# A change to a kernel

A Trainium2 kernel in raw Bass. Each change is traced through the code before it is run; then its result is given, and at the end why.

## The inputs

From the reference program:

~~~python
kernel_name = 'mk_gnn_preln_d4_gnn_r32_7fdc14'
~~~

The reference program's inputs, by name, type and shape:

~~~text
x: float32 [3125, 128]
src: int32 [53125]
dst: int32 [53125]
edge_type_8: int32 [53125]
edge_weight: float32 [53125]
L0_gnn_W1: float32 [128, 128]
L0_gnn_W2: float32 [128, 128]
L0_gnn_a_s: float32 [128]
L0_gnn_a_t: float32 [128]
L1_gnn_weight: float32 [4, 128, 128]
L1_gnn_w_comp: float32 [8, 4]
L1_gnn_root_weight: float32 [128, 128]
L1_gnn_bias: float32 [128]
L2_gnn_W1: float32 [128, 128]
L2_gnn_b1: float32 [128]
L2_gnn_g1: float32 [128]
L2_gnn_be1: float32 [128]
L2_gnn_W2: float32 [128, 128]
L2_gnn_b2: float32 [128]
L2_gnn_g2: float32 [128]
L2_gnn_be2: float32 [128]
L3_gnn_Wq1: float32 [128, 128]
L3_gnn_bq1: float32 [128]
L3_gnn_Wk1: float32 [128, 128]
L3_gnn_bk1: float32 [128]
L3_gnn_Wv1: float32 [128, 128]
L3_gnn_bv1: float32 [128]
L3_gnn_We1: float32 [1, 128]
L3_gnn_Ws1: float32 [128, 128]
L3_gnn_bs1: float32 [128]
L3_gnn_Wq2: float32 [128, 128]
L3_gnn_bq2: float32 [128]
L3_gnn_Wk2: float32 [128, 128]
L3_gnn_bk2: float32 [128]
L3_gnn_Wv2: float32 [128, 128]
L3_gnn_bv2: float32 [128]
L3_gnn_We2: float32 [1, 128]
L3_gnn_Ws2: float32 [128, 128]
L3_gnn_bs2: float32 [128]
~~~

## The kernel

This version passes the check below. Parts that the changes do not touch are left out, as marked.

~~~python
import concourse.bass as bass
from concourse import mybir
from contextlib import ExitStack
class Tally:
    def __init__(self, sem):
        self.sem, self.n, self.at = sem, 0, None
    def enter(self, i, per):
        self.at = (i, per, self.n)
    def leave(self, trips):
        _, per, start = self.at
        self.n, self.at = start + per * trips, None
    def leave_iteration(self):
# ... lines 13 to 19 left out
def gnn_stack_kernel(nc, A, out):
    f32, bf16, i32, u32, u8 = mybir.dt.float32, mybir.dt.bfloat16, mybir.dt.int32, mybir.dt.uint32, mybir.dt.uint8
    ALU, ACT, AX = mybir.AluOpType, mybir.ActivationFunctionType, mybir.AxisListType
    ds = bass.ds
    N, D = A["x"].shape
    E = A["src"].shape[0]
    P = 128
    TPG, GPC = 4, 8
    TPC = TPG * GPC
    NCH = -(-E // (P * TPC))
    T = NCH * TPC
    EP = T * P
    NB = 2 * -(-(N + P) // (2 * P))
    NP = NB * P
    NBK = -(-N // P)
    NV = NBK * P
    NG = NCH * GPC
    SPAN = TPG * P
    assert TPG == 4 and NG % 4 == 0
    QS = 4
    TS = 4
    RSLOTS = [24, 15, 15]
# ... lines 42 to 48 stand in the diff
    BIG = 1e30
    EPS = 1e-5
    LASTROWS = N - (N // P) * P
    FULLB = N // P
    BATCH = [(0, 2), (2, 5)] + [(b, min(b + 5, NBK)) for b in range(5, NBK, 5)]
# ... lines 54 to 58 left out
    assert NP % NCH == 0 and NCH * TPC * P - E < P and TPC * HEADS == P
    ctx = ExitStack()
    with ctx:
        ctx.enter_context(nc.allow_non_contiguous_dma(reason="columns of a few vectors, and one value for each window"))
        def sb(name, shape, dt=f32):
            return ctx.enter_context(nc.sbuf_tensor(name, shape, dt))
        def sem(name):
            return ctx.enter_context(nc.semaphore(name))
        def dram(name, shape, dt=f32):
            return nc.dram_tensor(name, shape, dt).ap()
        dpad = dram("dst_padded", (EP + 2,), i32)
        drow = dram("dst_in_window", (EP,), bf16)
        penrow_d = dram("open_tiles", (2, NCH, TPC), bf16)
        att0_d = dram("gat_rows", (NV, 132))
# ... lines 73 to 78 stand in the diff
        hT = sb("h_transposed", [P, NP])
        numS = sb("sums_transposed", [P, N + SPAN])
        extS = sb("extra_sums_transposed", [8, N + SPAN])
        numT, extT = numS[:, 0:NP], extS[:, 0:NP]
        ring = sb("gathered_rows", [P, RSLOTS[1] * TPG * 2 * D])
# ... lines 84 to 88 left out
        dstP = sb("dst_in_window_by_edge", [P, T])
        startP = sb("segment_start_by_edge", [P, T], bf16)
        ewP = sb("edge_weight_by_edge", [P, T])
        srcI = sb("src_index", [P, T], i32)
# ... lines 93 to 104 left out
        Sb = sb("edge_node_onehot", [P, SBN, TPG, P])
        prod = sb("query_key_products", [P, 2, TPG * D])
        msg = sb("messages", [P, 2, TPG, D])
        STa = sb("window_distance", [P, 2, TPG * P], bf16)
        ST = sb("node_edge_onehot", [P, 2, TPG * P])
        drow_sb = sb("dst_in_window_row", [P, 2, 2 * TPG * P], bf16)
        qwin = sb("query_window", [P, QS, TPG, 132])
# ... lines 112 to 149 left out
        small = sb("gcn_small", [P, 16])
        pads_sb = Sb[0:1, 0].rearrange("p t j -> p (t j)")[:, 0:1 + P].bitcast(i32)
        iota_pi = sb("partition_int", [P, 1], i32)
        ones_f = sb("ones", [P, P])
        headmask = sb("head_mask", [P, HEADS])
        sel_deg = M2s[0:8, :]
# ... lines 156 to 171 stand in the diff
                           for a, n in ((0, 6), (6, 2), (8, 8)))
        offsets_f = msg[0:1, 0].rearrange("p t d -> p (t d)")[:, 0:T]
        tmpA = msg[:, 1, :, :]
        tmpB = msg[:, 0, :, :]
        basisW = prod[:, 1, :].rearrange("p (b d) -> p b d", d=D)
        wqT = ST[:, 0, 0:2 * P].rearrange("p (q d) -> p q d", d=P)
        blkT = msg[:, 1, 0:2, :]
        iota_i = hrow[:, 0, :].bitcast(i32)
        dst3 = [ring[:, j * NCH * P:(j + 1) * NCH * P].rearrange("q (c p) -> q c p", p=P) for j in range(3)]
        base_col = ring[0:TPC, 3 * NCH * P:3 * NCH * P + NCH]
        penB_in = ring[0:1, 3 * NCH * P + P:3 * NCH * P + P + NCH * P // 2].bitcast(bf16).rearrange("q (c h t) -> q c h t", h=HEADS, t=TPC)
# ... lines 183 to 191 left out
        QX = [ctx.enter_context(nc.psum_tensor(f"QX{i}", [P, TPG, 256], f32)) for i in range(2)]
        NU = [ctx.enter_context(nc.psum_tensor(f"NU{i}", [P, 512], f32)) for i in range(2)]
        MID = ctx.enter_context(nc.psum_tensor("MID", [P, 512], f32))
        MTB = ctx.enter_context(nc.psum_tensor("MTB", [P, 512], f32))
        HP = [MID, MTB]
        QXf = [q[:].rearrange("p t w -> p (t w)") for q in QX]
        names = """query_pads_stored tstored0 tstored1 tstored2 tstored3 tstored4 staged_odd part_ready ext_zeroed edge_ready
# ... lines 199 to 202 left out
            k_used ex_used ex_ready rows_used
            drow_in0 drow_in1 st_ready expand_done prod_done qwe_kept
            alpha_ready xT_ready scans_ready rows_ready rowscan_ready cols_ready M_ready MT_ready am_ready
            delta_ready fac_psum ident_ready wprep_done we_ready r0_ready tab_kept rescaled gsum_done lin_used p_ready fac_ready msg_ready s_ready nu_ready nu_used factors_ready
            zeroed stats_ready sqrt_done norm_ready h_row hT_psum hT_block tab_psum staged stored0 stored1
# ... lines 208 to 214 stand in the diff
        qwin_in = [sem(f"qwin_in{g}") for g in range(QS)]
        NDL = 16 * (3 * HEADS + 3)
        NWEIGHTS = 6 + 2 * 11 + 4 + 6
        SBASE = [0, 4 * NG, 5 * NG, NG, 2 * NG, 3 * NG]
# ... lines 219 to 223 left out
        STORE, TOTAL, OF_BLOCK = [], [], []
        count = [0] * NSLOT
        for n in range(8):
            slots = min(NSLOT, 4096 // (TABW[n] * GROUPS[n][0]))
            b0, groups, of = 0, [], {}
# ... lines 229 to 239 left out
        CH = [(q, min(q + 512, NV)) for q in range(0, NV, 512)]
        NCHK = len(CH)
        def staged_rows(n, b):
            slot, b0, m, before = STORE[n][OF_BLOCK[n][b]]
            at = STAGE_AT[n] + (slot * GROUPS[n][0] + b - b0) * TABW[n]
            return stage[:, at:at + TABW[n]], slot, before
        block = ctx.enter_context(nc.Block())
        ATT = [dict(k=0, H=1, table=att0_d, width=132, win=q0_d, ww=4, v0=0),
# ... lines 248 to 253 stand in the diff
        def in_slot(s, ring_size):
            return s // ring_size + 1
        def landed(k, s):
            slot = s % RSLOTS[k]
            before = sum(-(-(NG - slot) // RSLOTS[j]) for j in range(k) if slot < RSLOTS[j])
            return 16 * TPG * (before + in_slot(s, RSLOTS[k]))
        def rows_of(a, s):
            rows = ring[:, 0:RSLOTS[a["k"]] * TPG * a["width"]].rearrange("p (t w) -> p t w", w=a["width"])
# ... lines 262 to 273 left out
        def _(sp):
# ... lines 275 to 283 left out
            for name, to in (("src", src_in.bitcast(i32)), ("edge_type_8", type_in.bitcast(i32)), ("edge_weight", ew_in)):
# ... lines 285 to 288 left out
                sp.dma_start(to[rows:rows + 1, NCH - 1, 0:E - full - rows * P],
                             A[name][full + rows * P:E].unsqueeze(0)).then_inc(S["edges_loaded"], 16)
# ... lines 291 to 298 left out
            sp.dma_start(baseI[:], dpad[1:EP + 1].rearrange("(g q) -> g q", q=P)[:, 0].unsqueeze(0)).then_inc(S["dst_loaded"], 16)
            sp.dma_start(nbI[:], dpad[0:EP].rearrange("(c q) -> c q", q=TPC * P)[:, 0].unsqueeze(0)).then_inc(S["dst_loaded"], 16)
            def store_tables(n, parts):
                for slot, b0, m, _ in STORE[n]:
                    if n == 3:
                        sp.wait_ge(S["staged"], STG[3] + (b0 + m + 1) // 2)
                        sp.wait_ge(S["staged_odd"], (b0 + m) // 2)
                    else:
                        sp.wait_ge(S["staged"], STG[n] + b0 + m)
                    at = STAGE_AT[n] + slot * GROUPS[n][0] * TABW[n]
                    rows = stage[:, at:at + m * TABW[n]].rearrange("p (b w) -> p b w", w=TABW[n])
                    for table, width, off in parts:
                        sp.dma_start(table[b0 * P:(b0 + m) * P, :].rearrange("(b p) d -> p b d", p=P),
                                     rows[:, :, off:off + width]).then_inc(S[f"tstored{slot}"], 16)
            def tables_stored(n):
                for slot in range(NSLOT):
                    sp.wait_ge(S[f"tstored{slot}"], TOTAL[n][slot])
            def attention_inputs(a):
# ... lines 317 to 329 left out
                for s in range(NG):
# ... lines 331 to 335 left out
                    for t in range(TPG):
                        sp.dma_start(qwin[:, s % QS, t, 0:a["ww"]].bitcast(u8),
                                     win[ds(bases[t], P * row)].rearrange("(p w) -> p w", w=row)).then_inc(qwin_in[s % QS], 16)
# ... lines 339 to 345 left out
            sp.wait_ge(S["stored1"], 16)
            for h in range(HEADS):
                sp.dma_start(penF_row[:, :, h, 1:TPC + 1], penrow_d[0:1]).then_inc(S["pen_loaded"], 16)
                sp.dma_start(penB_in[:, :, h, 0:TPC - 1], penrow_d[1:2, :, 0:TPC - 1]).then_inc(S["pen_loaded"], 16)
            sp.wait_ge(S["stored0"], 16)
# ... lines 351 to 359 stand in the diff
                tables_stored(QUERY[j])
                attention_inputs(ATT[1 + j])
            for b0, b1 in ((0, 6), (6, 12), (12, 18), (18, 22), (22, FULLB)):
                sp.wait_ge(S["xo_ready"], b1)
                sp.dma_start(out[b0 * P:b1 * P, :].rearrange("(b p) d -> p b d", p=P), xN[:, b0:b1, :]).then_inc(S["out_stored0"], 16)
# ... lines 365 to 368 left out
        def _(pool):
# ... lines 370 to 391 left out
            def attention_gathers(n, a):
# ... lines 393 to 395 left out
                for s in range(NG):
# ... lines 397 to 403 left out
                    for t in range(TPG):
                        pool.indirect_dma_start(
                            out=rows_of(a, s)[:, t, :], out_offset=None, in_=a["table"],
                            in_offset=bass.IndirectOffsetOnAxis(ap=srcI[:, TPG * s + t:TPG * s + t + 1].bitcast(u32), axis=0)
                        ).then_inc(gathered[s % slots], 16)
            def linear_gathers(n, p):
# ... lines 410 to 423 stand in the diff
                    m = b1 - b0
                    part = edge_part[:, b0:b1, :]
                    own.step(pool.tensor_tensor(
                        part.rearrange("p b (h d) -> p b h d", h=HEADS),
                        WeB[j][:].rearrange("p (h d) -> p h d", h=HEADS).unsqueeze(1).broadcast_to([P, m, HEADS, HD]),
                        exN2[:, b0:b1, 0:4].unsqueeze(3).broadcast_to([P, m, HEADS, HD]), ALU.mult))
                    pool.wait_ge(own.sem, own.value())
                    last = pool.tensor_tensor(part, part, brow[:, 1 + j, :].unsqueeze(1).broadcast_to([P, m, D]), ALU.add)
# ... lines 432 to 439 left out
            pool.memset(numS[:, 0:NV], 0.0).then_inc(S["zeroed"], 1)
            linear_gathers(1, LIN[0])
            pool.wait_ge(S["deg_psum"], 13)
            pool.memset(extS[:, 0:NV], 0.0).then_inc(S["ext_zeroed"], 1)
            linear_gathers(2, LIN[1])
            linear_gathers(3, LIN[2])
            pool.wait_ge(S["hT_all"], 2 * NCHK)
            pool.memset(numS[:, 0:NV], 0.0).then_inc(S["zeroed"], 1)
# ... lines 448 to 450 left out
            pool.memset(extS[:, 0:NV], 0.0).then_inc(S["ext_zeroed"], 1)
            pool.wait_ge(S["fin_psum"], 4 * NBK)
            pool.memset(numS[:, 0:NV], 0.0).then_inc(S["zeroed"], 1)
# ... lines 454 to 456 left out
        def _(act):
            own = Tally(S["act_own"])
            act.wait_ge(S["consts_ready"], 1)
            act.dma_start(dpad[0:1].unsqueeze(0), pads_sb[0:1, 0:1]).then_inc(S["pads_stored"], 16)
            act.dma_start(dpad[E + 1:EP + 2].unsqueeze(0), pads_sb[0:1, 1:EP + 2 - E]).then_inc(S["pads_stored"], 16)
# ... lines 462 to 486 left out
            act.dma_start(q0_d[NV:NP, :], fill[0:NP - NV, 0:4]).then_inc(S["query_pads_stored"], 16)
            act.dma_start(q_d[NV:NP, :], fill[0:NP - NV, 0:132]).then_inc(S["query_pads_stored"], 16)
# ... lines 489 to 491 left out
            act.copy(R0[:, D:D + 2], QXf[1][:, 3 * D:3 * D + 2]).then_inc(S["r0_ready"], 1)
            act.copy(G1T[:], QXf[1][:, D:2 * D])
            act.copy(G2T[:], QXf[1][:, 2 * D:3 * D])
            act.copy(wqT.rearrange("p a b -> p (a b)"), QXf[1][:, 512:768]).then_inc(S["wT_used"], 1)
# ... lines 496 to 501 left out
            act.copy(facs[:], neg_iota_p[:].broadcast_to([P, 2])).then_inc(S["wprep_done"], 1)
# ... lines 503 to 512 left out
            def turned(b, m):
                act.wait_ge(S["hT_psum"], NBK * m + b + 1)
                act.copy(hT[:, b * P:(b + 1) * P], HP[b % 2][:, 0:P]).then_inc(S["hT_block"], 1)
            def stage_table(b, n):
                to, slot, before = staged_rows(n, b)
                act.wait_ge(S["tab_psum"], NBK * n + b + 1)
                act.wait_ge(S[f"tstored{slot}"], before)
                if n == 0:
                    act.copy(to[:, 0:132], QXf[b % 2][:, 0:132]).then_inc(S["tab_kept"], 1)
                elif n == 1:
                    act.copy(to, QXf[b % 2][:, 0:NREL * D]).then_inc(S["staged"], 1)
                else:
                    act.activation(to, QXf[b % 2][:, 0:D], ACT.Copy, scale=dinvN[:, b:b + 1]).then_inc(S["staged"], 1)
# ... lines 526 to 536 left out
            def attention(a):
                k, b, cb, H = a["k"], att_base(a), a["k"] * NCH, a["H"]
                L3 = k > 0
                def targets(s):
                    half = s // 2 % 2
                    if s % 2 == 0:
                        act.wait_ge(S[f"drow_in{half}"], 16 * (k * (NG // 4) + s // 4 + 1))
# ... lines 544 to 548 left out
                def edge_terms(s):
                    act.wait_ge(S["expand_done"], b + s + 1)
                    if L3:
                        g = s % GPC
                        act.wait_ge(S["k_used"], (k - 1) * NG + s + 1)
                        act.copy(qwe[:, s // GPC % 2, :, TPG * g:TPG * (g + 1)].rearrange("p h t -> p t h"),
                                 QX[s % 2][:, :, D:D + HEADS]).then_inc(S["qwe_kept"], 1)
                def exponentials(c):
# ... lines 557 to 562 left out
                    act.activation(facs[0:ex, 1:2], MID[0:ex, 387:388], ACT.Exp).then_inc(S["fac_ready"], 1)
                def edge_onehots(s):
                    to = Sb[:, s % SBN]
# ... lines 566 to 574 left out
                    act.activation(to, to, ACT.Relu, bias=1.0, scale=-1.0).then_inc(S["s_ready"], 1)
# ... lines 576 to 589 left out
            act.wait_ge(S["deg_ready"], 1)
            act.activation(dinvN[:, 0:NBK], exN[:, 0:NBK, 2], ACT.Sqrt, bias=1.0).then_inc(S["deg_sqrt"], 1)
            norm_tables(1, 1)
            for j in range(13):
                act.wait_ge(S["deg_psum"], j + 1)
                act.activation(dinvT[:, j * 256:(j + 1) * 256], QXf[j % 2][:, 0:256], ACT.Sqrt, bias=1.0
                               ).then_inc(S["deg_sqrt"], 1)
            norm_tables(2, 2)
            def graph_norm(j):
                act.wait_ge(S["gsq_ready"], 2 * j + 1)
                act.activation(squares, numT[:, 0:N], ACT.Square, bias=small[:, 2:3], accum_out=small[:, 3:4]
                               ).then_inc(S["gsum_ready"], 1)
                act.wait_ge(S["gsum_psum"], 2 * j + 2)
                act.activation(small[:, 4:5], MTB[:, 1:2], ACT.Sqrt, bias=eps_t[:], scale=1.0 / (N * D)).then_inc(S["gsqrt_done"], 1)
                act.wait_ge(S["gsq_ready"], 2 * j + 2)
# ... lines 605 to 610 stand in the diff
            for q in range(NCHK):
                for b in range(CH[q][0] // P, CH[q][1] // P):
                    if b % 2 == 0:
# ... lines 614 to 619 stand in the diff
            norm_tables(3, 4)
            attention(ATT[1])
            for b in range(NBK):
                turned(b, 4)
            attention(ATT[2])
        @block.vector
        def _(dve):
            d = Tally(S["dve"])
            def then(ins):
                dve.wait_ge(d.sem, d.step(ins))
            def tt(o, x, y, op):
                return dve.tensor_tensor(o, x, y, op)
# ... lines 632 to 635 left out
            dve.tensor_scalar(ident[:], iota_j[:], small[:, 15:16], None, ALU.is_equal).then_inc(S["ident_ready"], 1)
# ... lines 637 to 645 left out
            for q in range(2):
                dve.tensor_scalar(hrow[:, q, :], ones_f[:], wecol[:, 2 + q:3 + q], None, ALU.mult)
                dve.tensor_scalar(WeH8[q][:, 4:8], headmask[:], wecol[:, q:q + 1], None, ALU.mult).then_inc(S["we_ready"], 1)
# ... lines 649 to 659 left out
            dve.tensor_copy(ewP[:], QXf[0][:, 0:T]).then_inc(S["idx_ready"], 1)
            dve.wait_ge(S["r0_ready"], 1)
            then(tt(R0[:, 130:131], R0[:, 128:129], R0[:, 129:130], ALU.add))
            dve.tensor_scalar(R0[:, 131:132], R0[:, 130:131], 0.2, None, ALU.mult).then_inc(S["r0_ready"], 1)
# ... lines 664 to 685 left out
            def kept_rows(b):
                to, slot, before = staged_rows(0, b)
                dve.wait_ge(S["tab_kept"], b + 1)
                dve.tensor_copy(wx[:, b, :], QXf[b % 2][:, 0:D])
                tt(to[:, 132:133], to[:, 130:131], to[:, 131:132], ALU.max).then_inc(S["staged"], 1)
            def stage_table(b, n):
                to, slot, before = staged_rows(n, b)
                dve.wait_ge(S["tab_psum"], NBK * n + b + 1)
                dve.wait_ge(S[f"tstored{slot}"], before)
                if n == 3:
                    dve.tensor_scalar(to, QXf[b % 2][:, 0:D], dinvN[:, b:b + 1], None, ALU.mult).then_inc(S["staged_odd"], 1)
                else:
                    j, at = (n - 4) // 2, (n - 4) % 2 * 2 * D
                    tt(to, QXf[(b + (n in QUERY)) % 2][:, 0:TABW[n]], bq[j][:, at:at + TABW[n]], ALU.add).then_inc(S["staged"], 1)
            def new_rows(b, f):
# ... lines 701 to 708 left out
                elif f == 1:
                    tt(tmpA[:, b % 2, :], o, brow[:, 0, :], ALU.add).then_inc(S["fin_used"], 1)
                    dve.wait_ge(S["fin_used"], NBK + b + 1)
                    then(dve.scalar_tensor_tensor(xb, tmpA[:, b % 2, :], 0.0, xb, ALU.max, ALU.add))
                else:
                    tt(xb, o, xb, ALU.add).then_inc(S["fin_used"], 1)
# ... lines 715 to 734 left out
            def attention(a):
# ... lines 736 to 738 left out
                kb = (k - 1) * NG
# ... lines 740 to 758 left out
                def add_sums(s):
# ... lines 760 to 763 left out
                    if s % GPC == 0:
                        dve.wait_ge(S["rescaled"], cb + s // GPC + 1)
                    elif not L3 or s + LAG >= NG:
                        dve.wait_ge(S["ex_used"], b + s)
                    tt(numS[:, w], numS[:, w], NU[s % 2][:], ALU.add).then_inc(S["nu_used"], 1)
                    dve.wait_ge(S["ex_ready"], b + s + 1)
                    tt(extS[0:ex, w], extS[0:ex, w], MTB[0:ex, 0:SPAN], ALU.add).then_inc(S["ex_used"], 1)
# ... lines 771 to 783 left out
                def scores(c):
                    if L3:
                        dve.wait_ge(S["qwe_kept"], kb + GPC * c + GPC)
                        then(tt(am[:], qwe[:, c % 2], ewP[:, c * TPC:(c + 1) * TPC].unsqueeze(1).broadcast_to([P, HEADS, TPC]), ALU.mult))
                        tt(alpha[:], am[:], alphax[:], ALU.add).then_inc(S["alpha_ready"], 1)
                    else:
                        dve.wait_ge(S["expand_done"], b + GPC * c + GPC)
                        for g in range(GPC):
                            dve.wait_ge(gathered[(GPC * c + g) % RSLOTS[k]], landed(k, GPC * c + g))
# ... lines 793 to 797 left out
                        tt(alphax[:, 0, :], alpha[:, 0, :], qx[:, :, 3], ALU.max).then_inc(S["alpha_ready"], 1)
# ... lines 799 to 816 left out
                def segment_maxima(c):
# ... lines 818 to 820 left out
                    tt(Ms[0:LN, :], Ms[0:LN, :], M2s[0:LN, :], ALU.max).then_inc(S["M_ready"], 1)
                def below_maxima(c):
# ... lines 823 to 835 left out
                    dve.tensor_scalar((delta_ext3 if L3 else delta_ext0)[:, 0:2 * H].rearrange("p (a h) -> p a h", h=H), dl,
                                      cont_row[:, c:c + 1], None, ALU.mult).then_inc(S["delta_ready"], 1)
# ... lines 838 to 845 left out
                def rescale(c):
                    shared, = load_values(dve, nbI[0:1, c:c + 1], f"shared_{k}_{c}", 1, N)
                    dve.wait_ge(S["fac_ready"], cb + c + 1)
                    if c:
                        dve.wait_ge(S["ex_used"], b + GPC * c)
                    w = ds(shared, 1)
                    dve.tensor_scalar(numT[:, w], numT[:, w], facs[:, 0:1], None, ALU.mult)
                    dve.tensor_scalar(extT[0:ex, w], extT[0:ex, w], facs[0:ex, 1:2], None, ALU.mult).then_inc(S["rescaled"], 1)
# ... lines 854 to 869 left out
                dve.wait_ge(S["ex_used"], b + NG)
            def linear(p):
# ... lines 872 to 876 left out
                def onehots(k):
                    K = NG * p["k"] + k
                    if k >= GPC:
                        dve.wait_ge(S["rows_used"], K - GPC + 1)
# ... lines 881 to 892 stand in the diff
                        piece = dinvT[:, c * (NP // NCH):(c + 1) * (NP // NCH)]
                        dve.reciprocal(piece, piece)
                    if k % 4 == 0:
                        held["base"] = load_values(dve, span_baseI[0:1, k:k + 4], f"lin_span_{K}", 4, N)
                    dve.wait_ge(S["rows_used"], K + 1)
                    if k:
# ... lines 899 to 904 stand in the diff
                EXT[0] += 1
                then(dve.tensor_copy(exN[:, 0:NBK, :].rearrange("p b e -> p (b e)"), MID[:, 0:8 * NBK]))
            EXT = [0]
            dve.wait_ge(S["x_loaded"], 32)
# ... lines 909 to 911 left out
            then(tt(dst_rel, i3[1][0:TPC], base_col.bitcast(i32).unsqueeze(2).broadcast_to([TPC, NCH, P]), ALU.subtract))
            dve.tensor_copy(drow_out, dst_rel)
            tt(dst3[0], i3[1], i3[0], ALU.not_equal)
            then(tt(dst3[2], i3[1], i3[2], ALU.not_equal))
            dve.tensor_scalar(nbI[:], nbI[:], 0, None, ALU.max)
            dve.tensor_scalar(cont_row[:], dst3[0][0:1, :, 0], -1.0, 1.0, ALU.mult, ALU.add).then_inc(S["lanes_ready"], 1)
# ... lines 918 to 924 left out
            dve.tensor_scalar(baseI[:], tile_f, 4.0 * ATT[0]["ww"], None, ALU.mult).then_inc(S["offsets_ready"], 1)
# ... lines 926 to 933 left out
            dve.tensor_copy(startP[:], NU[1][:, 0:T]).then_inc(S["idx_ready"], 1)
# ... lines 935 to 940 left out
            dve.memset(done_mark[:], 0.0).then_inc(S["numT_ready"], 1)
# ... lines 942 to 944 left out
            dve.tensor_scalar(baseI[:], offsets_f, float(ATT[1]["ww"] // ATT[0]["ww"]), None, ALU.mult).then_inc(S["offsets_ready"], 1)
            dve.tensor_copy(sel_deg, ident[0:8, 2:3].broadcast_to([8, P])).then_inc(S["deg_ready"], 1)
# ... lines 947 to 954 left out
            dve.memset(done_mark[:], 0.0).then_inc(S["numT_ready"], 1)
            norm_tables(1, 2, 2)
            def graph_layer(j):
                for q in range(NCHK):
                    dve.wait_ge(S["gcn_pre_psum"], NCHK * j + q + 1)
                    w = slice(*CH[q])
                    tt(numS[:, w], QXf[q % 2][:, 0:CH[q][1] - CH[q][0]], dinvT[:, w], ALU.mult).then_inc(S["gcn_pre_used"], 1)
                linear(LIN[1 + j])
                tt(numS[:, N:NV], numS[:, N:NV], dinvT[:, N:NV], ALU.mult)
                dve.scalar_tensor_tensor(numT[:, 0:N], numT[:, 0:N], 1.0, dinvT[:, 0:N], ALU.mult, ALU.mult,
                                         accum_out=small[:, 0:1]).then_inc(S["gsum_ready"], 1)
# ... lines 966 to 970 left out
                dve.scalar_tensor_tensor(small[:, 2:3], MTB[:, 0:1], -1.0 / (N * D), bc, ALU.mult, ALU.add).then_inc(S["gsq_ready"], 1)
# ... lines 972 to 985 left out
            def scaled_rows(b, j):
# ... lines 987 to 992 left out
                tt(tmpB[:, b % 4, :], QXf[b % 2][:, 512:512 + D], edge_part[:, b, :], ALU.add).then_inc(S["fin_used"], 1)
            def summed_rows(b, j):
                dve.wait_ge(S["fin_used"], (3 + j) * NBK + b + 1)
                if j == 0:
                    if b >= 2:
                        dve.wait_ge(S["hT_psum"], 4 * NBK + b - 1)
                    tt(hrow[:, b % 2, :], tmpA[:, b % 4, :], tmpB[:, b % 4, :], ALU.add).then_inc(S["h_row"], 1)
                else:
                    tt(xN[:, b, :], tmpA[:, b % 4, :], tmpB[:, b % 4, :], ALU.add).then_inc(S["xo_ready"], 1)
            for j in range(2):
                attention(ATT[1 + j])
                dve.memset(done_mark[:], 0.0).then_inc(S["numT_ready"], 1)
# ... lines 1005 to 1007 left out
                tt(exN2[:, 0:NBK, 0:4], exN[:, 0:NBK, 4:8], exN2[:, 0:NBK, 4:8], ALU.mult).then_inc(S["part_ready"], 1)
# ... lines 1009 to 1018 left out
        def _(pe):
            I = ident
            def mm(o, l, r, start=True, stop=True):
                return pe.matmul(o, l, r, start=start, stop=stop)
# ... lines 1023 to 1051 left out
            def table_block(b, m, n):
                k = (b + (n in QUERY)) % 2
                if n == 3:
                    pe.wait_ge(S["hT_all"], b * P // 512 + 1)
# ... lines 1056 to 1074 left out
            def finish_block(b, f):
                if b == 0:
                    if f < 2 or f > 2:
                        pe.wait_ge(S["numT_ready"], (1, 2, None, 3, 4)[f])
                if f == 2:
                    pe.wait_ge(S["hT_all"], NCHK + b * P // 512 + 1)
# ... lines 1081 to 1105 left out
            def attention(a):
# ... lines 1107 to 1109 left out
                kb = (k - 1) * NG
                sb0 = SBASE[k]
                def expand(s):
                    c, g = divmod(s, GPC)
                    pe.wait_ge(S["st_ready"], b + s + 1)
                    pe.wait_ge(qwin_in[s % QS], 16 * TPG * (k * (NG // QS) + in_slot(s, QS)))
                    if L3:
                        if s >= 2:
                            pe.wait_ge(S["qwe_kept"], kb + s - 1)
                    elif g == 0 and c >= 2:
                        pe.wait_ge(S["am_ready"], cb + c - 1)
                    for t in range(TPG):
                        to = QX[s % 2][:, t, 0:132] if L3 else QXf[c % 2][:, 4 * (TPG * g + t):4 * (TPG * g + t) + 4]
                        last = mm(to, onehot_of(k, s)[:, t * P:(t + 1) * P], qwin[:, s % QS, t, 0:a["ww"]])
                    last.then_inc(S["expand_done"], 1)
                def turn_scores(c):
                    pe.wait_ge(S["alpha_ready"], cb + c + 1)
                    x = (alpha if L3 else alphax)[:].rearrange("p h t -> p (h t)")
                    pe.transpose(MID[:, 0:P], x, I[:]).then_inc(S["xT_ready"], 1)
                def tile_ends(c):
                    pe.wait_ge(S["scans_ready"], cb + c + 1)
                    mm(MID[0:1, P:2 * P], Fs[:, P - 1:P], I[:])
                    mm(MID[0:1, 2 * P:3 * P], Bs[:, 0:1], I[:]).then_inc(S["rows_ready"], 1)
                def tile_starts(c):
                    pe.wait_ge(S["rowscan_ready"], cb + c + 1)
                    mm(MID[:, 384:385], before_row[:], ones_row[:, 0:1])
                    mm(MID[:, 385:386], after_row[:], ones_row[:, 0:1]).then_inc(S["cols_ready"], 1)
                def turn_maxima(c):
                    pe.wait_ge(S["M_ready"], cb + c + 1)
                    pe.transpose(MID[:, 0:P], Ms[:], I[:]).then_inc(S["MT_ready"], 1)
# ... lines 1140 to 1144 left out
                def node_sums(s):
                    c, g = divmod(s, GPC)
                    off = offsets(s, f"off_{k}")
# ... lines 1148 to 1156 left out
                    for t in range(TPG):
                        last = mm(MTB[0:ex, ds(off[t], P)], pe8[:, c % 2, 0:ex, TPG * g + t], Sb[:, s % SBN, t, :], False, t == TPG - 1)
                    last.then_inc(S["ex_ready"], 1)
                HOPS = {0: (turn_scores, tile_ends), 1: (tile_starts, turn_maxima), 2: (spread_changes,)}
                for s in range(-1, last_step):
                    if 0 <= s + 1 < NG:
                        expand(s + 1)
                    if 0 <= s - LAG < NG:
                        node_sums(s - LAG)
                    c, r = divmod(s - GPC, GPC)
# ... lines 1167 to 1172 stand in the diff
                    off = offsets(k, f"lin_off_{p['k']}")
                    if K >= 2:
# ... lines 1175 to 1185 stand in the diff
                    last = pe.transpose(MID[:, 8 * b:8 * b + 8], extT[:, b * P:(b + 1) * P], I[0:8, 0:8])
                last.then_inc(S["ext_psum"], 1)
            def self_loops(j):
                for q in range(NCHK):
                    if q > 1:
                        pe.wait_ge(S["gcn_pre_used"], NCHK * j + q - 1)
# ... lines 1192 to 1197 left out
            def graph_sums(j):
                pe.wait_ge(S["gsum_done"], j + 1)
                mm(MTB[:, 0:1], ones_f[:], small[:, 1:2]).then_inc(S["gsum_psum"], 1)
                pe.wait_ge(S["gsum_ready"], 2 * j + 2)
                mm(MTB[:, 1:2], ones_f[:], small[:, 3:4]).then_inc(S["gsum_psum"], 1)
# ... lines 1203 to 1213 left out
            for q in range(13):
                pe.wait_ge(S["deg_sqrt"], max(q, 1))
                mm(QXf[q % 2][:, 0:256], sel_deg, extT[:, 256 * q:256 * q + 256]).then_inc(S["deg_psum"], 1)
# ... lines 1217 to 1259 left out
~~~

## The check

Each version is built for the chip and then run in the instruction-level simulator with its race detector on. The run must end, and the outputs must be finite and agree with the reference within bounds. A version can fail by a data race, a semaphore race, a deadlock, NaN or inf, wrong values, a read of memory that it has not written, or a refusal by the build. The simulator fills memory that was never written with NaN and refuses most reads of bytes that still belong to an earlier tile.

## Change 1, to the kernel above

~~~diff
--- before.py
+++ after.py
@@ -42,7 +42,8 @@
     FIRST_SLOT = [16, 0, 0]
     LAG = 12
     SBN = 3
-    LRING = 9
+    LRING = 8
+    TURN, LEAD = 7, 5
     AHEAD = 4
     HEADS, HD = 4, D // 4
     NREL, NBASE = A["L1_gnn_w_comp"].shape
@@ -73,6 +74,7 @@
         rel_d = dram("relation_rows", (NV * NREL, D))
         gcn_d = dram("gcn_rows", (NV, D))
         kv_d = dram("key_value_rows", (NV, 2 * D))
+        srow_d = dram("src_place_and_block", (2, EP), bf16)
         q0_d = dram("gat_target_scores", (NP, 4))
         q_d = dram("query_rows", (NP, 132))
         xN = sb("x_rows", [P, NB, D])
@@ -156,16 +158,32 @@
         done_mark = sb("done_mark", [1, 1])
         sbrow = sb("tile_backward_row", [1, P])
         wcomp = sb("relation_coefficients", [P, NREL * NBASE])
-        at_dinv = LRING * TPG * D
+        at_dinv = (LRING + 1) * TPG * D
         at_stage = at_dinv + NP
         at_part = at_stage + 4096
         assert at_part + NV <= RSLOTS[1] * TPG * 2 * D and RSLOTS[0] * TPG * 132 <= RSLOTS[1] * TPG * 2 * D
         lrows = ring[:, 0:at_dinv].rearrange("p (t w) -> p t w", w=D)
+        picked = lrows[:, LRING * TPG:(LRING + 1) * TPG, :]
         dinvT = ring[:, at_dinv:at_stage]
         stage = ring[:, at_stage:at_part]
         Sl = stage.rearrange("p (g t j) -> p g t j", t=TPG, j=P)
         edge_part = ring[:, at_part:at_part + NV].rearrange("p (b d) -> p b d", d=D)
         squares = ring[:, at_part:at_part + N]
+        table_rows = ring[:, at_part:at_part + NV].rearrange("p (b d) -> p b d", d=D)
+        src_onehot = ring[:, at_part:at_part + NV].bitcast(bf16).rearrange("p (k b e) -> p k b e", k=2, e=P)
+        src_f = prod[:, 0, 0:T]
+        src_turned = prod[:, 1, :]
+        src_block_f = msg[:, 0].rearrange("p t d -> p (t d)")
+        src_split = msg[:, 1].rearrange("p t d -> p (t d)").bitcast(bf16).rearrange("p (a n) -> p a n", a=2)
+        homes = [qwin[:].rearrange("p s t w -> p (s t w)").bitcast(bf16)[:, 0:3840].rearrange("p (b w) -> p b w", w=3 * D),
+                 Sb[:].rearrange("p s t j -> p (s t j)").bitcast(bf16)[:, 0:1920].rearrange("p (b w) -> p b w", w=3 * D),
+                 ST[:].rearrange("p k n -> p (k n)").bitcast(bf16)[:, 0:1920].rearrange("p (b w) -> p b w", w=3 * D),
+                 prod[:].rearrange("p k n -> p (k n)").bitcast(bf16)[:, 0:1920].rearrange("p (b w) -> p b w", w=3 * D)]
+        PARTED = [homes[0][:, 0:5, :], homes[0][:, 5:10, :], homes[1], homes[2], homes[3]]
+        place_block = STa
+        BLOCKS = [(0, 16, msg[:].rearrange("p a t d -> p (a t d)").bitcast(bf16)[:, 0:16 * P].rearrange("p (b e) -> p b e", e=P)),
+                  (16, NBK, Sb[:].rearrange("p s t j -> p (s t j)").bitcast(bf16)[:, 1920:1920 + 9 * P].rearrange("p (b e) -> p b e", e=P))]
+        assert NBK == 25
         W1nat, W2nat, g1nat, g2nat = (prod[:, 0, m * D:(m + 1) * D] for m in range(4))
         node_work = STa[:].rearrange("p k n -> p (k n)").bitcast(f32)
         stats, mv, exN2 = (node_work[:, NB * a:NB * (a + n)].rearrange("p (b n) -> p b n", n=n)
@@ -208,7 +226,9 @@
             gcn_pre_psum gcn_pre_used
             blk_copied fin_psum fin_used ext_psum  deg_psum deg_sqrt
             gsum_psum gsum_ready gsq_ready gsqrt_done gcn_done    out_stored0  xo_ready
-            numT_ready  hT_all deg_ready""".split()
+            numT_ready  hT_all deg_ready
+            src_turned src_split_ready src_rows_stored table_reloaded part1_ready rest_ready parts_ready
+            place_in0 place_in1 place_ready src_onehot_ready picked_psum picked_rows""".split()
         S = {n: sem(n) for n in names}
         gathered = [sem(f"gathered{g}") for g in range(max(RSLOTS))]
         lgathered = [sem(f"linear_gathered{g}") for g in range(LRING)]
@@ -248,6 +268,21 @@
                dict(k=1, H=HEADS, table=kv_d, width=2 * D, win=q_d, ww=132, v0=D),
                dict(k=2, H=HEADS, table=kv_d, width=2 * D, win=q_d, ww=132, v0=D)]
         LIN = [dict(k=0, table=rel_d, idx=relI), dict(k=1, table=gcn_d, idx=srcI), dict(k=2, table=gcn_d, idx=srcI)]
+        def by_matmul(p, k):
+            return p > 0 and k % TURN == TURN - 1
+        FETCHED = [(p, k) for p in range(3) for k in range(NG) if not by_matmul(p, k)]
+        FETCH_NO = {pk: q for q, pk in enumerate(FETCHED)}
+        PICKED = [(p, k) for p in range(3) for k in range(NG) if by_matmul(p, k)]
+        PICK_NO = {pk: q for q, pk in enumerate(PICKED)}
+        PICK_AT = {(p, k - LEAD + t): (p, k, t) for p, k in PICKED for t in range(TPG)}
+        PICKS = len(PICKED) // 2
+        def pick_no(p, k, t):
+            return TPG * PICK_NO[p, k] + t
+        def linear_rows(p, k):
+            if by_matmul(p, k):
+                return picked
+            q = FETCH_NO[p, k] % LRING
+            return lrows[:, TPG * q:TPG * q + TPG, :]
         ORDER = ["att0", "lin0", "lin1", "lin2", "att1", "att2"]
         att_base = lambda a: a["k"] * NG
         last_step = NG + LAG + 2
@@ -351,9 +386,28 @@
             tables_stored(0)
             sp.wait_ge(S["query_pads_stored"], 32)
             attention_inputs(ATT[0])
+            def picked_inputs(p, n):
+                tables_stored(n)
+                sp.dma_start(table_rows, gcn_d.rearrange("(b p) d -> p b d", p=P)).then_inc(S["table_reloaded"], 16)
+                for q, (_, k) in enumerate(PICKED[PICKS * (p - 1):PICKS * p]):
+                    done = PICKS * (p - 1) + q
+                    if done >= 2:
+                        sp.wait_ge(S["place_ready"], done - 1)
+                    sp.dma_start(drow_sb[:, done % 2, :].rearrange("p (a e) -> p a e", a=2),
+                                 srow_d[:, k * SPAN:(k + 1) * SPAN].unsqueeze(0).broadcast_to([P, 2, SPAN])
+                                 ).then_inc(S[f"place_in{done % 2}"], 16)
             store_tables(1, [(rel_d.rearrange("(n r) d -> n (r d)", r=NREL), NREL * D, 0)])
+            sp.wait_ge(S["src_split_ready"], 1)
+            for w in range(2):
+                sp.dma_start(srow_d[w, 0:3 * P * P].rearrange("(j t e) -> t j e", t=P, e=P),
+                             src_split[:, w, 0:3 * P].rearrange("p (j e) -> p j e", e=P)).then_inc(S["src_rows_stored"], 16)
+                sp.dma_start(srow_d[w, 3 * P * P:EP].rearrange("(t e) -> t e", e=P),
+                             src_split[0:T - 3 * P, w, 3 * P:4 * P]).then_inc(S["src_rows_stored"], 16)
             store_tables(2, [(gcn_d, D, 0)])
+            sp.wait_ge(S["src_rows_stored"], 16 * 4)
+            picked_inputs(1, 2)
             store_tables(3, [(gcn_d, D, 0)])
+            picked_inputs(2, 3)
             for j in range(2):
                 store_tables(KV[j], [(kv_d, 2 * D, 0)])
                 store_tables(QUERY[j], [(q_d, 132, 0)])
@@ -410,14 +464,17 @@
                 for slot in range(NSLOT):
                     pool.wait_ge(S[f"tstored{slot}"], TOTAL[n][slot])
                 for k in range(NG):
-                    K = NG * p["k"] + k
-                    if k >= LRING:
-                        pool.wait_ge(S["rows_used"], K - LRING + 1)
+                    if by_matmul(p["k"], k):
+                        continue
+                    q = FETCH_NO[p["k"], k]
+                    if q >= LRING:
+                        before, kb = FETCHED[q - LRING]
+                        pool.wait_ge(S["rows_used"], NG * before + kb + 1)
                     for t in range(TPG):
                         pool.indirect_dma_start(
-                            out=lrows[:, TPG * (K % LRING) + t, :], out_offset=None, in_=p["table"],
+                            out=linear_rows(p["k"], k)[:, t, :], out_offset=None, in_=p["table"],
                             in_offset=bass.IndirectOffsetOnAxis(ap=p["idx"][:, TPG * k + t:TPG * k + t + 1].bitcast(u32), axis=0)
-                        ).then_inc(lgathered[K % LRING], 16)
+                        ).then_inc(lgathered[q % LRING], 16)
             def edge_parts(j):
                 pool.wait_ge(S["part_ready"], j + 1)
                 for b0, b1 in ((0, 1), (1, 3), (3, 6), (6, 10), (10, 15), (15, 20), (20, NBK)):
@@ -605,6 +662,15 @@
             def graph_rows(q):
                 w = slice(*CH[q])
                 act.activation(hT[:, w], numT[:, w], ACT.Relu, bias=small[:, 7:8], scale=small[:, 6:7]).then_inc(S["hT_all"], 1)
+            def table_parts(j):
+                act.wait_ge(S["table_reloaded"], 16 * (j + 1))
+                for part in range(3):
+                    for c in range(5):
+                        if part:
+                            act.wait_ge(S["rest_ready"], 10 * j + 5 * (part - 1) + c + 1)
+                        last = act.copy(PARTED[c][:, :, part * D:(part + 1) * D], table_rows[:, 5 * c:5 * c + 5, :])
+                        last.then_inc(S["parts_ready"] if part == 2 else S["part1_ready"], 1)
+            table_parts(0)
             graph_norm(0)
             for q in range(2):
                 graph_rows(q)
@@ -614,6 +680,7 @@
                         stage_table(b, 3)
                 if q + 2 < NCHK:
                     graph_rows(q + 2)
+            table_parts(1)
             graph_norm(1)
             for q in range(NCHK):
                 graph_rows(q)
@@ -881,12 +948,71 @@
                     tt(Sl[:, k % GPC], iota_j[:].unsqueeze(1).broadcast_to([P, TPG, P]),
                        dstP[:, TPG * k:TPG * k + TPG].unsqueeze(2).broadcast_to([P, TPG, P]),
                        ALU.is_equal).then_inc(S["s_ready"], 1)
+                def source_rows():
+                    dve.tensor_copy(src_f, srcI[:]).then_inc(S["src_turned"], 1)
+                    dve.wait_ge(S["src_turned"], 2)
+                    pieces = ((slice(0, P), slice(0, 3 * P)), (slice(0, T - 3 * P), slice(3 * P, 4 * P)))
+                    for r, w in pieces:
+                        last = dve.tensor_scalar(src_block_f[r, w], MID[r, w], 1.0 / P, 12582912.0 - (P - 1) / (2.0 * P), ALU.mult, ALU.add)
+                    then(last)
+                    for r, w in pieces:
+                        last = dve.tensor_scalar(src_block_f[r, w], src_block_f[r, w], 12582912.0, None, ALU.subtract)
+                    then(last)
+                    for r, w in pieces:
+                        dve.scalar_tensor_tensor(src_split[r, 0, w], src_block_f[r, w], -float(P), MID[r, w], ALU.mult, ALU.add)
+                        last = dve.tensor_scalar(src_split[r, 1, w], src_block_f[r, w], 1.0, None, ALU.add)
+                    last.then_inc(S["src_split_ready"], 1)
+                def block_numbers():
+                    for b0, b1, to in BLOCKS:
+                        for b in range(b0, b1):
+                            last = dve.memset(to[:, b - b0, :], float(b + 1))
+                    then(last)
+                def table_rests():
+                    for part in range(2):
+                        for c in range(5):
+                            dve.wait_ge(S["part1_ready"], 10 * (p["k"] - 1) + 5 * part + c + 1)
+                            x = table_rows[:, 5 * c:5 * c + 5, :]
+                            tt(x, x, PARTED[c][:, :, part * D:(part + 1) * D], ALU.subtract).then_inc(S["rest_ready"], 1)
+                def places(k):
+                    q = PICK_NO[p["k"], k]
+                    dve.wait_ge(S[f"place_in{q % 2}"], 16 * (q // 2 + 1))
+                    if q >= 2:
+                        dve.wait_ge(S["src_onehot_ready"], TPG * (q - 1))
+                    dve.scalar_tensor_tensor(place_block[:, q % 2, :], drow_sb[:, q % 2, 0:SPAN], small[:, 15:16],
+                                             drow_sb[:, q % 2, SPAN:2 * SPAN], ALU.is_equal, ALU.mult).then_inc(S["place_ready"], 1)
+                def source_onehots(k, t):
+                    q, n = PICK_NO[p["k"], k], pick_no(p["k"], k, t)
+                    dve.wait_ge(S["place_ready"], q + 1)
+                    if n >= 2:
+                        dve.wait_ge(S["picked_psum"], n - 1)
+                    if t == 0 and k == TURN - 1:
+                        dve.wait_ge(S["parts_ready"], 5 * p["k"])
+                    for b0, b1, of in BLOCKS:
+                        last = tt(src_onehot[:, n % 2, b0:b1, :], of,
+                                  place_block[:, q % 2, t * P:(t + 1) * P].unsqueeze(1).broadcast_to([P, b1 - b0, P]), ALU.is_equal)
+                    last.then_inc(S["src_onehot_ready"], 1)
+                def picked_sums(k, t):
+                    n = pick_no(p["k"], k, t)
+                    dve.wait_ge(S["picked_psum"], n + 1)
+                    dve.tensor_reduce(picked[:, t, :], QXf[n % 2][:, 0:3 * D].rearrange("p (a d) -> p d a", a=3), AX.X, ALU.add
+                                      ).then_inc(S["picked_rows"], 1)
                 for k in range(AHEAD):
                     onehots(k)
+                if p["k"] == 0:
+                    source_rows()
+                else:
+                    if p["k"] == 1:
+                        block_numbers()
+                    table_rests()
                 for k in range(NG):
                     K = NG * p["k"] + k
                     if k + AHEAD < NG:
                         onehots(k + AHEAD)
+                    if (p["k"], k + 1) in PICK_AT:
+                        _, of, t = PICK_AT[p["k"], k + 1]
+                        if t == 0:
+                            places(of)
+                        source_onehots(of, t)
                     if p["k"] == 0 and k % GPC == 0:
                         c = k // GPC
                         dve.wait_ge(S["deg_sqrt"], 14)
@@ -899,6 +1025,8 @@
                         dve.wait_ge(S["lin_used"], K)
                     w = ds(held["base"][k % 4], SPAN)
                     tt(numS[:, w], numS[:, w], NU[k % 2][:], ALU.add).then_inc(S["lin_used"], 1)
+                    if (p["k"], k - 1) in PICK_AT:
+                        picked_sums(*PICK_AT[p["k"], k - 1][1:])
                 dve.wait_ge(S["lin_used"], NG * (p["k"] + 1))
             def extras():
                 dve.wait_ge(S["ext_psum"], EXT[0] + 1)
@@ -1167,6 +1295,22 @@
                     if r in HOPS and 0 <= c < NCH:
                         for hop in HOPS[r]:
                             hop(c)
+            def turn_sources():
+                pe.wait_ge(S["src_turned"], 1)
+                for j in range(3):
+                    pe.transpose(MID[:, j * P:(j + 1) * P], src_f[:, j * P:(j + 1) * P], I[:])
+                pe.transpose(MID[0:T - 3 * P, 3 * P:4 * P], src_f[:, 3 * P:T], I[:]).then_inc(S["src_turned"], 1)
+            def pick(p, k, t):
+                n = pick_no(p, k, t)
+                if n % (TPG * PICKS) == 0:
+                    pe.wait_ge(S["parts_ready"], 5 * p)
+                    pe.wait_ge(S["gcn_pre_used"], NCHK * p)
+                pe.wait_ge(S["src_onehot_ready"], n + 1)
+                if n >= 2:
+                    pe.wait_ge(S["picked_rows"], n - 1)
+                for b in range(NBK):
+                    last = mm(QXf[n % 2][:, 0:3 * D], src_onehot[:, n % 2, b, :], PARTED[b // 5][:, b % 5, :], b == 0, b == NBK - 1)
+                last.then_inc(S["picked_psum"], 1)
             def linear(p):
                 for k in range(NG):
                     K = NG * p["k"] + k
@@ -1175,11 +1319,19 @@
                         pe.wait_ge(S["lin_used"], K - 1)
                     clear(NU[k % 2], P)
                     pe.wait_ge(S["s_ready"], SBASE[3 + p["k"]] + k + 1)
-                    pe.wait_ge(lgathered[K % LRING], 16 * TPG * (K // LRING + 1))
+                    if by_matmul(p["k"], k):
+                        pe.wait_ge(S["picked_rows"], TPG * (PICK_NO[p["k"], k] + 1))
+                    else:
+                        q = FETCH_NO[p["k"], k]
+                        pe.wait_ge(lgathered[q % LRING], 16 * TPG * (q // LRING + 1))
                     for t in range(TPG):
-                        last = mm(NU[k % 2][:, ds(off[t], P)], lrows[:, TPG * (K % LRING) + t, :], Sl[:, k % GPC, t, :],
+                        last = mm(NU[k % 2][:, ds(off[t], P)], linear_rows(p["k"], k)[:, t, :], Sl[:, k % GPC, t, :],
                                   False, t == TPG - 1)
                     last.then_inc(S["rows_used"], 1)
+                    if p["k"] == 0 and k == 0:
+                        turn_sources()
+                    if (p["k"], k) in PICK_AT:
+                        pick(*PICK_AT[p["k"], k])
             def transposes_of_extras(j):
                 pe.wait_ge(S["numT_ready"], (1, 3, 4)[j])
                 for b in range(NBK):
~~~

### Trace

1. Hunks in order.
- `LRING` goes from 9 to 8; `TURN, LEAD = 7, 5` are new.
- New DRAM `srow_d` (2, EP) bf16.
- `at_dinv` uses `LRING + 1`. `picked`, `table_rows` and `src_onehot` are views of `ring`. New aliases lie on `prod`, `msg`, `qwin`, `Sb`, `ST` and `STa`.
- New semaphores are added.
- `by_matmul`, `FETCHED`, `PICKED` and `PICK_AT` are added.
- SP stores `src_split`, reloads the table and loads place rows.
- Pool skips picked groups.
- ACT gains `table_parts`.
- DVE gains `source_rows`, `block_numbers`, `table_rests`, `places`, `source_onehots` and `picked_sums`.
- PE gains `turn_sources` and `pick`.

2. Sizes. The extra-row loop of 13 times 256 columns gives NP = 3328, and NBK = 25 gives NV = 3200. `NP % NCH == 0` together with the 3P to 4P split fits NCH = 13, T = 416 and NG = 104. A query row of D followed by HEADS columns inside 132 gives D = 128. The ring has 15·4·256 = 15360 columns. `at_dinv` = 9·4·128 = 4608, as before, `at_stage` = 7936, `at_part` = 12032, and its end is 15232. Everything fits, and `picked` takes columns 4096 to 4607.

3. Alias sizes. `qwin` holds 4224 bf16 against 3840 used. `Sb` holds 3072 against 1920 + 1152 = 3072. `ST` and `prod` hold 2048 against 1920. `msg` holds 2048 = 16·128. `src_onehot` is 2·25·128 = 6400 bf16 = 3200 words. All fit, and the two views in `Sb` are disjoint.

4. Schedule of picks. Picked k are 6, 13, ..., 97, which is 14 per pass, so `PICKS` = 14. For k = 6 the picks sit at steps 1 to 4. DVE emits the onehots for step 1 at k = 0, and PE picks after its matmuls of k = 1. `picked_sums` for step 1 comes at k = 2, and PE needs `picked_rows` 4 at k = 6, which comes at DVE k = 5. The last group, 97, uses steps 92 to 95. Could pick n = 2 wait on a later sum? It needs `picked_rows` 1 at step 3, and DVE gives it at k = 2 after adding sums 2, which PE has already issued. No cycle appears.

5. Fetch slots. The first pass has 104 fetched groups and the others 90 each. Pool reuses slot q only after `rows_used` reaches the count for `FETCHED[q - LRING]`. PE waits for `16 * TPG * (q // LRING + 1)`. For q = 8 this is slot 0 and value 128. The counts agree. Rewriting `picked` for group 13 begins only at k = 9, after DVE has waited for `rows_used` 10 of that pass, so group 6 has been read.

6. Table split. ACT copies 5 chunks for part 0, then waits for `rest_ready` 1 to 5, then 6 to 10. DVE waits for `part1_ready` 1 to 10. The 10 first increments come from parts 0 and 1, and part 2 increments `parts_ready` to 5. The second pass uses 11 to 20 and 10. `source_onehots` waits for `parts_ready` before overwriting `table_rows`. This closes.

7. `turn_sources` writes 384 columns and then a 32-row piece at column 384 of MID, one 2 KiB bank. PE waits for `src_turned` 1 and DVE for 2 before reading. The later transposes of extras come after the `numT_ready` that follows the DVE reads. `pick` writes columns 0:384 of one QX bank, waits for `gcn_pre_used`, and reuses a bank only after `picked_rows`. These accesses close.

8. Block arithmetic in `source_rows`: `1.0 / P, 12582912.0 - (P - 1) / (2.0 * P), ALU.mult, ALU.add`. The second constant is 12582911.504 in Python. The Trainium skill (DVE scalar operands) says an instruction immediate is fp32. At 1.5·2^23 the fp32 spacing is 1, so the constant becomes 12582912. Is the offset of -0.496 then lost? For src = 100, 0.78 + 12582912 rounds to 12582913, so the block is 1 and the place is 100 - 128 = -28. `places` compares this with `small[:, 15:16]`, the partition index from which `ident` is built, and no partition matches. About half the edges of each picked group would receive a zero row. This is a second fault, in the values.

9. Lifetime of `src_split`. It is `msg[:, 1]` as bf16; plane 0 is 512 bf16, which are the fp32 words 0 to 255 of `msg[:, 1]`. DVE writes it, then increments `src_split_ready`. SP waits for that and issues four DMAs that read it, each with `.then_inc(S["src_rows_stored"], 16)`.

10. Who writes those bytes next? `tmpA = msg[:, 1, :, :]`, and `new_rows` with f == 1 does `tt(tmpA[:, b % 2, :], o, brow[:, 0, :], ALU.add)`. For b = 0 and 1 that covers words 0 to 255, exactly plane 0. It runs in `norm_tables(1, 2, 2)` on DVE, after the relation pass. Is there a DVE wait on the store?

11. The semaphore `src_rows_stored` is new with this change, so no left-out line can wait for it. The only wait is `sp.wait_ge(S["src_rows_stored"], 16 * 4)`, placed after `store_tables(2, ...)`. Those stores themselves wait for `staged` values made from the rows that `new_rows` produces. Hence even SP observes the completion only later. What DVE can see from SP before block 0 of f == 1 are older DMAs, among them table stores up to the `tstored` counts of table 1, all issued before the `src_split` DMAs. `place_in` and `table_reloaded` come later still.

12. Could queue order close it? The DMA page of the Trainium skill says completion is not FIFO per issuing engine, and that the full semaphore count is the ordering. The long relation pass gives time but no edge. The DMA read of `src_split` and the DVE write of `tmpA` are therefore unordered on every schedule. `block_numbers` later rewrites all of `msg`, plane 1 included.

13. Remaining places. `drow_sb` reuse waits for `place_ready`, and `place_block` reuse waits for `src_onehot_ready`. The reload into `table_rows` for the second pass follows the stores of table 3, after ACT has written `squares` and PE has finished the first pass. Nothing further is found.

14. Weighing. The unordered pair on `msg[:, 1]` is met at the first block of the second finish, before any picked row is used. The rounding constant would spoil the values later. The forecast is a report by the race detector first, with wrong values as the alternative should the store be treated as ordered.

Verdict before the run: it fails with a data race (chance of passing: 7 in 100).

### Result

The version failed with a data race.

~~~text
RaceCondition: Single-core race (core 0)
WRITE(messages) without proper synchronization with prior op READ(messages) that updates src_rows_stored to 16, but this WRITE only waited on src_rows_stored >= 0. The prior op is SDMA packets on HWDGE queue of SP (qSPDynamicHW) engines 0,1,2,3,4,5,6,7,8,9,10,11,12,13,14,15 (#541 on engine 0).
Prior Instruction I-895 :  SP DMACopy wait:S[src_split_ready]>=1 out=[dt.bfloat16@src_place_and_block_set:[[128, 128], [16384, 3], [1, 128]]] in=[dt.bfloat16@messages_set+1024:[[2048, 128], [128, 3], [1, 128]]] queue=qSPDynamicHW mode=Copy oob_is_err=True cce_op=AluOpType.bypass single_packet=False ant_dge_precooked=True  update:S[src_rows_stored]+=16
Current Instruction I-19424 : DVE TensorTensor wait:S[fin_psum]>=26 out=[dt.float32@messages_set+512:[[1024, 128], [1, 128]]] in=[dt.float32@NU0_set:[[512, 128], [1, 128]], dt.float32@bias_rows_set:[[384, 128], [1, 128]]] op=AluOpType.add  update:S[fin_used]++1
~~~

## Trying a fix

Steps 9 to 11 found this race: I-895, the first `src_split` store (`src_rows_stored` to 16), reads bytes that I-19424, the first `tmpA` write (`fin_psum` 26), overwrites. DVE needs all four stores, 64. Step 8's lost offset is mended too.

~~~diff
--- before.py
+++ after.py
@@ -954,8 +954,8 @@
                     pieces = ((slice(0, P), slice(0, 3 * P)), (slice(0, T - 3 * P), slice(3 * P, 4 * P)))
                     for r, w in pieces:
-                        last = dve.tensor_scalar(src_block_f[r, w], MID[r, w], 1.0 / P, 12582912.0 - (P - 1) / (2.0 * P), ALU.mult, ALU.add)
+                        last = dve.tensor_scalar(src_block_f[r, w], MID[r, w], (P - 1) / 2.0, 12582912.0 * P, ALU.subtract, ALU.add)
                     then(last)
                     for r, w in pieces:
-                        last = dve.tensor_scalar(src_block_f[r, w], src_block_f[r, w], 12582912.0, None, ALU.subtract)
+                        last = dve.tensor_scalar(src_block_f[r, w], src_block_f[r, w], 12582912.0 * P, 1.0 / P, ALU.subtract, ALU.mult)
                     then(last)
                     for r, w in pieces:
@@ -1082,4 +1082,5 @@
             linear(LIN[0])
             dve.memset(done_mark[:], 0.0).then_inc(S["numT_ready"], 1)
+            dve.wait_ge(S["src_rows_stored"], 16 * 4)
             norm_tables(1, 2, 2)
             def graph_layer(j):
~~~

The wait for 64 precedes both the `tmpA` writes and `block_numbers`. It adds no cycle: `src_split_ready` is raised before it, and SP needs only table 1 stored. For block arithmetic, 63.5 is subtracted exactly and 1.5·2^30 has spacing 128, so each source rounds down to its block without a tie. The main risk is another lifetime clash of the new aliases in left-out lines, likely only in the two later passes. Chance of passing: 72 in 100.

The patched version passed the check.

The run confirms no race, deadlock or out-of-bounds output; the patched version was not run on a chip. The wait cures the fault and keeps the whole change. It gives up any overlap between the stores and the start of DVE's `norm_tables(1, 2, 2)`. The rounding hunk is correct by arithmetic, but neither hunk was run alone, so the check does not show that this one was needed.

## Why change 1 failed

The deciding rule is in the Trainium skill's DMA page: only the full completion count shows that a DMA has finished. Before the change no printed line had a DMA read `msg[:, 1]`, so, as far as the printed lines show, waits between compute engines were enough for `tmpA`.

The second fault's rule is that an immediate is fp32: a magic rounding constant cannot carry an offset that is not a multiple of its own spacing, so such an offset has to be applied separately.

On a chip the pair is equally unordered. Whether it would bite is not run: the DMAs are issued before most of the relation pass, so likely finish early, but nothing guarantees it.

The trace in hindsight. The forecast was right, and by the reported pair. Steps 9 to 11 decided it, and they hold.

Step 2 inferred D = 128, and NBK = 25 is asserted in the diff; the message's row sizes and its `fin_psum` count agree. Steps 10 and 11 leaned on the left-out body of `norm_tables`; the message confirms the write, and that it had waited for no count of `src_rows_stored`.

Step 8's second fault holds by arithmetic, but its effect was not run: the failing run stopped earlier, and the patched version mends both faults at once. The wait for all four stores covers the later `block_numbers` overwrite in step 12 too.

To carry over. When a change parks data for a DMA store in a borrowed buffer, find the buffer's next writer under every alias and check that its engine has, directly or through a chain of waits, seen the store's full completion count. When a rounding constant is folded with a small offset into one immediate, round it to fp32 first.
